# A change to a kernel

A Trainium2 kernel in raw Bass. Each change is traced through the code before it is run; then its result is given, and at the end why.

## The inputs

From the reference program:

~~~python
kernel_name = 'mk_decoder_preln_d1_seqx_r4_39f440'
~~~

The reference program's inputs, by name, type and shape:

~~~text
x: float32 [16, 128, 256]
ctx_1024: float32 [16, 128, 256]
L0_attn_W_qkv: float32 [256, 768]
L0_attn_W_proj: float32 [256, 256]
L0_attn_b_proj: float32 [256]
L0_attn_lambda_q1: float32 [8]
L0_attn_lambda_k1: float32 [8]
L0_attn_lambda_q2: float32 [8]
L0_attn_lambda_k2: float32 [8]
L0_attn_subln_w: float32 [16]
L0_xattn_Wq: float32 [256, 256]
L0_xattn_bq: float32 [256]
L0_xattn_Wk: float32 [256, 256]
L0_xattn_bk: float32 [256]
L0_xattn_Wv: float32 [256, 256]
L0_xattn_bv: float32 [256]
L0_xattn_Wf: float32 [256, 256]
L0_xattn_bf: float32 [256]
L0_ffn_router_w: float32 [256, 16]
L0_ffn_expert_bias: float32 [16]
L0_ffn_shared_w1: float32 [1, 256, 1024]
L0_ffn_shared_w2: float32 [1, 256, 1024]
L0_ffn_shared_w3: float32 [1, 1024, 256]
L0_ffn_routed_w1: float32 [16, 256, 256]
L0_ffn_routed_w2: float32 [16, 256, 256]
L0_ffn_routed_w3: float32 [16, 256, 256]
~~~

## The kernel

This version passes the check below. Parts that the changes do not touch are left out, as marked.

~~~python
from contextlib import ExitStack
import numpy as np
import concourse.bass as bass
from concourse import mybir
ALU = mybir.AluOpType
ACT = mybir.ActivationFunctionType
F32 = mybir.dt.float32
BF16 = mybir.dt.bfloat16
I32 = mybir.dt.int32
U32 = mybir.dt.uint32
AX_X = mybir.AxisListType.X
ds = bass.ds
P = 128
NB, D = 16, 256
T = NB * P
KT = D // P
H, HD = 16, 8
VD = 2 * HD
VP = 32
LAMBDA_INIT = 0.8 - 0.6 * float(np.exp(-0.3 * 12))
EPS = 1e-5
FLT_MAX = float(np.finfo(np.float32).max)
SQ_MAX = (FLT_MAX / VD) ** 0.5 * (1 - 2.0 ** -20)
SUM_MAX = FLT_MAX / VD ** 2
TEMPERATURE = 8.0
NE, RH, SH = 16, 256, 1024
NT = 2 * T // P + NE
ZT, EL = 4, 4
CB = 4
NC = NB // CB
CT = CB * P
PAIRS = [(0, 0), (1, 1), (0, 2), (1, 0), (2, 0), (0, 1)]
Q_RUNS = [(0, 0, 2), (2, 0, 3), (5, 0, 1)]
K_RUNS = [(0, 0, 3), (3, 0, 1), (4, 0, 2)]
HU = H // 2
MU = 2 * HU
MG = P // 2
FETCHES = 2 * (len(Q_RUNS) + len(K_RUNS))
STORES = 3
UNITS, LEAD = 3, 3
STEPS = 2 * NB
KQ = len(PAIRS) * HD
KM = KQ + 3
FS = SH // P
class Own:
    def __init__(self, eng, sem):
        self.eng, self.sem, self.n = eng, sem, 0
    def mark(self, ins):
        ins.then_inc(self.sem, 1)
        self.n += 1
    def settle(self):
        self.eng.wait_ge(self.sem, self.n)
def decoder_layer(nc, x, ctx_1024, W_qkv, W_proj, b_proj, lq1, lk1, lq2, lk2, subln_w,
# ... lines 54 to 56 left out
    with es:
        def sb(name, shape, dt=F32, stack=es):
            return stack.enter_context(nc.sbuf_tensor(name, shape, dt))
        def sem(name):
            return es.enter_context(nc.semaphore(name))
        ps = es.enter_context(nc.psum_tensor("ps", [P, 8, 512], F32))
        X = sb("X", [P, NB, D])
        ident = sb("ident", [P, P])
# ... lines 65 to 67 left out
        minus_half = sb("minus_half", [P, 64])
        bq_c = sb("bq_c", [P, KT])
        bk_c = sb("bk_c", [P, KT])
        sub_c = sb("sub_c", [P, 1])
        lam = sb("lam", [P, 4, HD])
        lw = sb("lw", [P, 8])
        neg_lam = sb("neg_lam", [P, 1])
        class Norm:
            def __init__(self, name, alloc, bank):
                self.st = alloc("st" + name, [P, CB, 6])
                self.mv = alloc("mv" + name, [P, CB, 2])
# ... lines 79 to 88 left out
        norm = Norm("", sb, 0)
        xT = norm.xT
        p2 = ExitStack()
        Wp = sb("Wp", [P, 2, D], F32, p2)
        WT = {n: sb("WT" + n, [P, KT, D], F32, p2) for n in ("q", "k", "v", "f")}
        Cx = sb("Cx", [P, NB, D], F32, p2)
        bp_b = sb("bp_b", [P, D], F32, p2)
        bv_b = sb("bv_b", [P, D], F32, p2)
        bf_b = sb("bf_b", [P, D], F32, p2)
        zero = sb("zero", [P, D], F32, p2)
        fits = sb("fits", [P, CB * 16], F32, p2)
# ... lines 100 to 106 left out
        Wraw = sb("Wraw", [P, 4, KT, D], F32, p1)
# ... lines 108 to 113 left out
        OT = sb("OT", [P, 2, 512], F32, s2)
# ... lines 115 to 124 left out
        def wt(name, shape):
            return wts.enter_context(nc.sbuf_tensor(name, shape, F32, side="right"))
# ... lines 127 to 129 left out
        XN = wt("XN", [P, NB, D])
# ... lines 131 to 134 left out
        s3 = ExitStack()
        On = sb("On", [P, CB * 16, VD], F32, s3)
        oT = sb("oT", [P, CB, 2, P], F32, s3)
        xc = sb("xc", [P, CB, D], F32, s3)
        cT = sb("cT", [P, KT, CT], F32, s3)
        qT = sb("qT", [P, KT, CT], F32, s3)
        kT = sb("kT", [P, KT, CT], F32, s3)
        vp = sb("vp", [P, CB, D], F32, s3)
        nm = sb("nm", [P, CB], F32, s3)
        den = sb("den", [P, CB], F32, s3)
        pr_ = sb("pr_", [P, CB, P], F32, s3)
        pT = sb("pT", [P, CB, P], F32, s3)
        coT = sb("coT", [P, CB, KT * P], F32, s3)
        fo = xc
        s3.close()
        p2.close()
# ... lines 151 to 165 left out
        both = sb("both", [P, NB, NE], F32, sr)
        before = sb("before", [P, NB + 1, NE], F32, sr)
        back = sb("back", [P, NE], F32, sr)
        ones = sb("ones", [P, P], F32, sr)
        earlier = sb("earlier", [P, P], F32, sr)
# ... lines 171 to 188 left out
        V = Own(nc.vector, sem("vector_order"))
        G = Own(nc.gpsimd, sem("gpsimd_order"))
        x_in = [sem(f"x_in{c}") for c in range(NC)]
        W_in, later_in, ctx_in = sem("W_qkv_in"), sem("later_in"), sem("ctx_in")
# ... lines 193 to 201 left out
        m_put = [sem(f"max_put{q}") for q in range(4)]
        s_done, exped, pv_done, o_turned, inverted, weighed, combined = (
            sem(n) for n in ("s_done", "exped", "pv_done", "o_turned", "inverted", "weighed", "combined"))
        wt_turned, wt_put, lam_summed, lam_exped, lam_made, wp_made = (
            sem(n) for n in ("wt_turned", "wt_put", "lam_summed", "lam_exped", "lam_made", "wp_made"))
        o_clipped, o_squared, o_summed, o_eps, o_scaled, bp_added, o_normed = (
            sem(n) for n in ("o_clipped", "o_squared", "o_summed", "o_eps", "o_scaled", "bp_added", "o_normed"))
        ctx_copied, ctx_turned, cT_put, keys_made, kT_put, vals_made, vp_put, o_made = (
            sem(n) for n in ("ctx_copied", "ctx_turned", "cT_put", "keys_made", "kT_put", "vals_made", "vp_put", "o_made"))
        x_added, ctx_added, q_made, qT_put, s_made, nm_made, p_exped, p_normed, p_turned, pT_put = (
            sem(n) for n in ("x_added", "ctx_added", "q_made", "qT_put", "s_made", "nm_made", "p_exped", "p_normed",
                             "p_turned", "pT_put"))
        co_made, coT_put, f_made, fo_put, gelued, x_done = (
            sem(n) for n in ("co_made", "coT_put", "f_made", "fo_put", "gelued", "x_done"))
        zeroed, xT_stored, XN_put = sem("x_slots_zeroed"), sem("xT_stored"), sem("XN_put")
        logits_made, logits_put, sigmoided = sem("logits_made"), sem("logits_put"), sem("sigmoided")
        xT_in = [sem(f"xT_in{c}") for c in range(NC)]
# ... lines 219 to 230 left out
        LATER = 16 * (2 + 3 + 4 + 16 + 4)
        def rows(t, c):
            return t[:, c * CB:(c + 1) * CB, :]
        def batch(s):
            return s // (2 * CB) * CB + s % CB
        def parts_of(q, part):
            return mpart[:, q, 0:6 * HU].rearrange("p (m i a h) -> p i a m h", m=2, i=3, a=2)[:, part, :, :, :]
        def attn_of(c):
            return Ob[:, c * CB:(c + 1) * CB, :, :, :, :].rearrange("p b a k i d -> p (b a k i) d")
        def wide2(v):
            return v[:, :].unsqueeze(1).to_broadcast([P, 2, D])
        def wide(v):
            return v[:, :].unsqueeze(1).to_broadcast([P, NB, NE])
        def per_token(v):
            return v.unsqueeze(2).to_broadcast([P, NB, NE])
        def flat(v):
            return v[:, :, :].rearrange("p j e -> p (j e)")
        def tensor_program():
            t = nc.tensor
            def turn(N, n):
                for j in range(CB):
                    t.wait_ge(N.normed, CB * n + j + 1)
                    if n and j == 0:
                        t.wait_ge(N.put, 2 * n)
                    for k in range(KT):
                        lo = (j % 2 * KT + k) * P
                        r = t.transpose(ps[:, N.bank + j // 2, lo:lo + P], N.xn[:, j, k * P:(k + 1) * P], ident[:, :])
                    if j % 2:
                        r.then_inc(N.turned, 1)
            def qkv(c):
                t.wait_ge(norm.put, 2 * (c + 1))
                for f in range(4):
                    if c:
                        t.wait_ge(rests, 4 * (c - 1) + f + 1)
                    for k in range(KT):
                        r = t.matmul(ps[:, 2 + f, :], Wqk[:, k, f, :, :].rearrange("p d m -> p (d m)"), xT[:, k, :],
                                     start=(k == 0), stop=(k == KT - 1))
                    r.then_inc(qk_made, 1)
                for j in range(CB):
                    if c or j >= 2:
                        t.wait_ge(vt_put, CB * c + j - 1)
                    for k in range(KT):
                        r = t.matmul(ps[:, 6 + j % 2, 0:D], xT[:, k, j * P:(j + 1) * P], Wqkv[:, k, 2 * D:3 * D],
                                     start=(k == 0), stop=(k == KT - 1))
                    r.then_inc(v_made, 1)
            def scores(s, a):
                u, lo, n = s // CB % UNITS, s % CB * P, 2 * s + a
                if a == 0:
                    t.wait_ge(packed[u], 16 * FETCHES * (s // CB // UNITS + 1))
                if n >= 2:
                    t.wait_ge(maxed, n - 1)
                for h in range(4):
                    for m in range(2):
                        at = slice(MG * m, MG * m + KQ)
                        r = t.matmul(ps[:, 2 * a + m, h * P:(h + 1) * P], Qp[u][at, 4 * a + h, lo:lo + P],
                                     Kp[u][at, 4 * a + h, lo:lo + P], start=True, stop=True, tile_position=(MG * m, 0))
                r.then_inc(scored, 1)
            def turn_max(s):
                t.wait_ge(parted, s + 1)
                if s:
                    t.wait_ge(m_copied, s)
                t.transpose(ps[:, 7, 0:P // 2].bitcast(BF16), mpart[:, s % 4, :], identb[:, :]).then_inc(m_turned, 1)
# ... lines 293 to 312 left out
                                 prob[:, n:n + 2, h * P:(h + 1) * P],
                                 start=True, stop=True, tile_position=(0, VP * h))
                r.then_inc(pv_done, 1)
            def turn_weights():
                t.wait_ge(later_in, LATER)
                for i in range(4):
                    if i == 3:
                        t.wait_ge(wt_put, 3)
                    for e in range(KT):
                        for k in range(KT):
                            r = t.transpose(ps[:, 4 + i % 3, k * D + e * P:k * D + (e + 1) * P],
                                            Wraw[:, i, e, k * P:(k + 1) * P], ident[:, :])
                    r.then_inc(wt_turned, 1)
                t.wait_ge(wt_put, 4)
            def turn_context(c):
                t.wait_ge(ctx_copied, c + 1)
                for j in range(CB):
                    for k in range(KT):
                        lo = (j % 2 * KT + k) * P
                        r = t.transpose(ps[:, 6 + j // 2, lo:lo + P], xc[:, j, k * P:(k + 1) * P], ident[:, :])
                    if j % 2:
                        r.then_inc(ctx_turned, 1)
            def project_keys(c):
                t.wait_ge(cT_put, 2 * (c + 1))
                for e in range(KT):
                    for k in range(KT):
                        r = t.matmul(ps[:, 2 + e, :], WT["k"][:, k, e * P:(e + 1) * P], cT[:, k, :],
                                     start=(k == 0), stop=(k == KT - 1))
                    r.then_inc(keys_made, 1)
            def project_queries(c):
                t.wait_ge(norm.put, 2 * (NC + c + 1))
                if c:
                    t.wait_ge(fo_put, 2 * c)
                for e in range(KT):
                    for k in range(KT):
                        r = t.matmul(ps[:, 4 + e, :], WT["q"][:, k, e * P:(e + 1) * P], xT[:, k, :],
                                     start=(k == 0), stop=(k == KT - 1))
                    r.then_inc(q_made, 1)
            def project_values(c):
                t.wait_ge(kT_put, 2 * (c + 1))
                for j in range(CB):
                    for k in range(KT):
                        r = t.matmul(ps[:, 2 + j // 2, j % 2 * D:(j % 2 + 1) * D], cT[:, k, j * P:(j + 1) * P],
                                     WT["v"][:, k, :], start=(k == 0), stop=(k == KT - 1))
                    if j % 2:
                        r.then_inc(vals_made, 1)
            def project_o(c):
                t.wait_ge(vp_put, 2 * (c + 1))
                t.wait_ge(o_normed, c + 1)
                for j in range(CB):
                    for a in range(2):
                        r = t.matmul(ps[:, 2 + j // 2, j % 2 * D:(j % 2 + 1) * D], oT[:, j, a, :], Wp[:, a, :],
                                     start=(a == 0), stop=(a == 1))
                    if j % 2:
                        r.then_inc(o_made, 1)
            def route_logits(c, bank):
                t.wait_ge(norm3.put, 2 * (c + 1))
                for j in range(CB):
                    for k in range(KT):
                        r = t.matmul(ps[:, bank, j * NE:(j + 1) * NE], norm3.xT[:, k, j * P:(j + 1) * P], Wr[:, k, :],
                                     start=(k == 0), stop=(k == KT - 1))
                r.then_inc(logits_made, 1)
            def cross(c):
                more, route = c < NC - 1, c > 0
                if more:
                    turn_context(c + 1)
                    t.wait_ge(x_added, 2 * (c + 1))
                    project_keys(c + 1)
                if c:
                    t.wait_ge(p_exped, c)
                turn(norm, NC + c)
                project_queries(c)
                if route:
                    turn(norm3, c - 1)
                t.wait_ge(qT_put, 2 * (c + 1))
                t.wait_ge(kT_put, 2 * (c + 1))
                for j in range(CB):
                    for k in range(KT):
                        r = t.matmul(ps[:, 0, j * P:(j + 1) * P], qT[:, k, j * P:(j + 1) * P],
                                     kT[:, k, j * P:(j + 1) * P], start=(k == 0), stop=(k == KT - 1))
                r.then_inc(s_made, 1)
                if route:
                    route_logits(c - 1, 1)
                if more:
                    project_values(c + 1)
                for j in range(CB):
                    t.wait_ge(p_normed, CB * c + j + 1)
                    r = t.transpose(ps[:, 4, j * P:(j + 1) * P], pr_[:, j, :], ident[:, :])
                r.then_inc(p_turned, 1)
                t.wait_ge(pT_put, c + 1)
                t.wait_ge(vp_put, 2 * (c + 1))
                for j in range(CB):
                    for e in range(KT):
                        lo = (j % 2 * KT + e) * P
                        r = t.matmul(ps[:, 6 + j // 2, lo:lo + P], vp[:, j, e * P:(e + 1) * P], pT[:, j, :],
                                     start=True, stop=True)
                    if j % 2:
                        r.then_inc(co_made, 1)
                t.wait_ge(coT_put, 2 * (c + 1))
                for j in range(CB):
                    for k in range(KT):
                        r = t.matmul(ps[:, 4 + j // 2, j % 2 * D:(j % 2 + 1) * D], coT[:, j, k * P:(k + 1) * P],
                                     WT["f"][:, k, :], start=(k == 0), stop=(k == KT - 1))
                    if j % 2:
                        r.then_inc(f_made, 1)
                if more:
                    project_o(c + 1)
            def shared_up(c, f):
                n = FS * c + f
                if f == 0:
                    t.wait_ge(xT_in[c], 16)
                if n >= 2:
                    t.wait_ge(gated, n - 1)
                for w, bank in ((W1s, 2 * (f % 2)), (W2s, 2 * (f % 2) + 1)):
                    for k in range(KT):
                        r = t.matmul(ps[:, bank, :], w[:, k, f * P:(f + 1) * P], xTs[c % 2][:, k, :],
                                     start=(k == 0), stop=(k == KT - 1))
                r.then_inc(up_made, 1)
# ... lines 431 to 490 left out
            for j in range(LEAD):
                for a in range(2):
                    scores(j, a)
                if j == 0:
                    turn_weights()
                if j >= 1:
                    t.wait_ge(identb_made, 1)
                    turn_max(j - 1)
# ... lines 499 to 515 left out
            project_values(0)
            t.wait_ge(wp_made, 1)
            project_o(0)
            t.wait_ge(router_in, 32)
            for c in range(NC):
                cross(c)
            t.wait_ge(shared_in, 48)
            t.wait_ge(fo_put, 2 * NC)
            t.wait_ge(p_exped, NC)
            shared_up(0, 0)
            shared_up(0, 1)
            t.wait_ge(coT_put, 2 * NC)
            turn(norm3, NC - 1)
            shared_up(0, 2)
            route_logits(NC - 1, 5)
# ... lines 531 to 565 left out
        def vector_program():
# ... lines 567 to 598 left out
            def split(c):
                if c < NC - 1:
                    v.wait_ge(x_in[c + 1], 16)
                    stats(norm, c + 1, c + 1)
                for f in range(4):
                    n = 4 * c + f
                    v.wait_ge(firsts, n + 1)
                    if n >= 2:
                        v.wait_ge(thirds, n - 1)
                    v.tensor_tensor(rest[:, f % 2, :], ps[:, 2 + f, :], part[:, 0, f, :], ALU.subtract).then_inc(rests, 1)
                    v.wait_ge(rests, n + 1)
                    if c and f == 0:
                        v.wait_ge(parts_stored, 16 * STORES * c)
                    v.tensor_copy(part[:, 1, f, :], rest[:, f % 2, :]).then_inc(seconds, 1)
                    if c < NC - 1 and f == 1:
                        normalize(norm, c + 1, c + 1)
            def max_of(s, a):
                if a == 0 and s >= 4:
                    v.wait_ge(parted, s - 3)
                v.wait_ge(scored, 2 * s + a + 1)
                v.tensor_reduce(nmax[:, s % 4, a, :, :], ps[:, 2 * a:2 * a + 2, :].rearrange("p m (h t) -> p m h t", h=4),
                                AX_X, ALU.max, negate=True).then_inc(maxed, 1)
# ... lines 621 to 625 left out
            def invert(s):
                v.wait_ge(o_turned, s + 1)
                v.reciprocal(rden[:, s % 2, :, :],
                             OT[:, s % 2, :].rearrange("p (a k d) -> p a k d", a=4, k=4)[:, :, :, VD]).then_inc(inverted, 1)
            def prepare_weights():
                v.wait_ge(later_in, LATER)
                for i in range(2):
                    r = v.tensor_tensor(lam[:, 2 * i, :], lam[:, 2 * i, :], lam[:, 2 * i + 1, :], ALU.mult)
                V.mark(r)
                V.settle()
                for i in range(2):
                    r = v.tensor_reduce(lw[:, i:i + 1], lam[:, 2 * i, :], AX_X, ALU.add)
                r.then_inc(lam_summed, 1)
                v.wait_ge(lam_exped, 1)
                V.mark(v.tensor_tensor(lw[:, 4:5], lw[:, 3:4], lw[:, 2:3], ALU.subtract))
                V.settle()
                v.tensor_scalar(neg_lam[:, :], lw[:, 4:5], -LAMBDA_INIT, None, ALU.add).then_inc(lam_made, 1)
                v.tensor_scalar(Wp[:, :, :], Wp[:, :, :], sub_c[:, 0:1], 1.0 - LAMBDA_INIT,
                                ALU.mult, ALU.mult).then_inc(wp_made, 1)
            def clip_o(c):
                v.wait_ge(combined, 2 * CB * (c + 1))
                V.mark(v.tensor_scalar(sq[:, :, :], attn_of(c), 1.0 / VD, SQ_MAX, ALU.mult, ALU.min))
                V.settle()
                v.tensor_scalar(sq[:, :, :], sq[:, :, :], -SQ_MAX, None, ALU.max).then_inc(o_clipped, 1)
            def sum_o(c):
                v.wait_ge(o_squared, c + 1)
# ... lines 652 to 660 left out
            def norm_o(c):
                if c:
                    v.wait_ge(o_scaled, c)
                V.mark(v.tensor_tensor(yo_[:, :], yo_[:, :], fits[:, :], ALU.mult))
                V.settle()
                V.mark(v.tensor_tensor(On[:, :, :], attn_of(c), yo_[:, :].unsqueeze(2).to_broadcast([P, 64, VD]), ALU.mult))
                V.settle()
                v.transpose(oT[:, :, :, :].rearrange("p b a t -> p (b a t)"),
                            On[:, :, :].rearrange("p b d -> p (b d)")).then_inc(o_normed, 1)
            def put_values(c):
                for i in range(2):
                    v.wait_ge(vals_made, 2 * c + i + 1)
                    v.tensor_tensor(vp[:, 2 * i:2 * i + 2, :], ps[:, 2 + i, :].rearrange("p (j d) -> p j d", j=2),
                                    wide2(bv_b), ALU.add).then_inc(vp_put, 1)
            def cross(c):
                more, route = c < NC - 1, c > 0
                for i in range(2):
                    v.wait_ge(o_made, 2 * c + i + 1)
                    v.wait_ge(bp_added, c + 1)
                    xi = X[:, c * CB + 2 * i:c * CB + 2 * i + 2, :]
                    v.tensor_tensor(xi, ps[:, 2 + i, :].rearrange("p (j d) -> p j d", j=2), xi, ALU.add).then_inc(x_added, 1)
                v.wait_ge(x_added, 2 * (c + 1))
                stats(norm, NC + c, c)
                normalize(norm, NC + c, c)
                if route:
                    v.wait_ge(x_done, 2 * c)
                    stats(norm3, c - 1, c - 1)
                if more:
                    clip_o(c + 1)
                if route:
                    if c >= 2:
                        v.wait_ge(XN_put, 16 * (c - 1))
                    normalize(norm3, c - 1, c - 1)
                if more:
                    sum_o(c + 1)
                v.wait_ge(s_made, c + 1)
                V.mark(v.tensor_reduce(nm[:, :], ps[:, 0, :].rearrange("p (j t) -> p j t", j=CB), AX_X, ALU.max, negate=True))
                V.settle()
                v.tensor_scalar(nm[:, :], nm[:, :], 1.0 / TEMPERATURE, None, ALU.mult).then_inc(nm_made, 1)
                if route:
                    v.wait_ge(logits_made, c)
                    v.tensor_copy(score[:, (c - 1) * CB:c * CB, :].rearrange("p j e -> p (j e)"),
                                  ps[:, 1, 0:CB * NE]).then_inc(logits_put, 1)
                v.wait_ge(p_exped, c + 1)
                V.mark(v.reciprocal(den[:, :], den[:, :]))
                V.settle()
                for j in range(CB):
                    v.tensor_scalar(pr_[:, j, :], pr_[:, j, :], den[:, j:j + 1], None, ALU.mult).then_inc(p_normed, 1)
                if more:
                    v.wait_ge(co_made, 2 * (c + 1))
                    put_values(c + 1)
                    norm_o(c + 1)
                for i in range(2):
                    v.wait_ge(f_made, 2 * c + i + 1)
                    v.tensor_tensor(fo[:, 2 * i:2 * i + 2, :], ps[:, 4 + i, :].rearrange("p (j d) -> p j d", j=2),
                                    wide2(bf_b), ALU.add).then_inc(fo_put, 1)
                v.wait_ge(ctx_added, c + 1)
                for i in range(2):
                    v.wait_ge(gelued, 2 * c + i + 1)
                    xi = X[:, c * CB + 2 * i:c * CB + 2 * i + 2, :]
                    v.tensor_tensor(xi, xi, fo[:, 2 * i:2 * i + 2, :], ALU.add).then_inc(x_done, 1)
            def shared_gate(c, f):
                n = FS * c + f
# ... lines 724 to 727 left out
            def shared_add(c, j):
                v.wait_ge(down_made, CB * c + j + 1)
                xj = X[:, c * CB + j, :]
                v.tensor_tensor(xj, ps[:, 4 + j, 0:D], xj, ALU.add).then_inc(shared_added, 1)
            def step(ins):
                V.mark(ins)
                V.settle()
# ... lines 735 to 789 left out
            def gate_routed(n):
                p = n % 2
                v.wait_ge(r_acted, n + 1)
                v.tensor_tensor(sa[:, p, :], sa[:, p, :], ps[:, 2 + p, RH:2 * RH], ALU.mult).then_inc(r_gated, 1)
# ... lines 794 to 799 left out
            def add_routed(c, j):
                b = c * CB + j
                v.scalar_tensor_tensor(X[:, b, :], back_to[0][:, b, :], gate[:, 0, b:b + 1], X[:, b, :],
                                       ALU.mult, ALU.add).then_inc(routed_added, 1)
                v.wait_ge(routed_added, 2 * b + 1)
                v.scalar_tensor_tensor(X[:, b, :], back_to[1][:, b, :], gate[:, 1, b:b + 1], X[:, b, :],
                                       ALU.mult, ALU.add).then_inc(routed_added, 1)
# ... lines 807 to 823 left out
                split(c)
            for j in range(LEAD):
                if j == 1:
                    prepare_weights()
                for a in range(2):
                    max_of(j, a)
            for s in range(STEPS):
# ... lines 831 to 890 left out
                add_routed(3, j)
        def scalar_program():
            a = nc.scalar
            def put_turned(N, n):
                for i in range(2):
                    a.wait_ge(N.turned, 2 * n + i + 1)
                    a.activation(N.xT[:, :, 2 * i * P:2 * (i + 1) * P].rearrange("p k (j t) -> p k j t", j=2),
                                 ps[:, N.bank + i, :].rearrange("p (j k t) -> p k j t", j=2, k=KT),
                                 ACT.Copy).then_inc(N.put, 1)
            def qkv(c):
                for f in range(4):
                    a.wait_ge(qk_made, 4 * c + f + 1)
                    if c and f == 0:
                        a.wait_ge(parts_stored, 16 * STORES * c)
                    a.activation(part[:, 0, f, :], ps[:, 2 + f, :], ACT.Copy).then_inc(firsts, 1)
                if c == 0:
                    a.wait_ge(v_ones, 1)
                for j in range(CB):
                    a.wait_ge(v_made, CB * c + j + 1)
                    a.activation(Vp[:, c * CB + j, :, 0:VD], ps[:, 6 + j % 2, 0:D].rearrange("p (h d) -> p h d", h=H),
                                 ACT.Copy).then_inc(vt_put, 1)
            def copy_max(s):
                a.wait_ge(m_turned, s + 1)
                if s >= 4:
                    a.wait_ge(m_put[s % 4], 32 * (s // 4))
                a.activation(mT[:, s % 4, :], ps[:, 7, 0:P // 2].bitcast(BF16), ACT.Copy).then_inc(m_copied, 1)
# ... lines 917 to 922 left out
            def square_o(c):
                a.wait_ge(o_clipped, c + 1)
                a.activation(sq[:, :, :], sq[:, :, :], ACT.Square).then_inc(o_squared, 1)
            def put_context(c):
                if c >= 2:
                    a.wait_ge(x_done, 2 * (c - 1))
                a.activation(xc[:, :, :], rows(Cx, c), ACT.Copy).then_inc(ctx_copied, 1)
                for i in range(2):
                    a.wait_ge(ctx_turned, 2 * c + i + 1)
                    a.activation(cT[:, :, 2 * i * P:2 * (i + 1) * P].rearrange("p k (j t) -> p k j t", j=2),
                                 ps[:, 6 + i, :].rearrange("p (j k t) -> p k j t", j=2, k=KT), ACT.Copy).then_inc(cT_put, 1)
            def put_keys(c):
                for e in range(KT):
                    a.wait_ge(keys_made, KT * c + e + 1)
                    a.activation(kT[:, e, :], ps[:, 2 + e, :], ACT.Identity, bias=bk_c[:, e:e + 1]).then_inc(kT_put, 1)
            def cross(c):
                more, route = c < NC - 1, c > 0
                if more:
                    put_context(c + 1)
                put_turned(norm, NC + c)
                if more:
                    square_o(c + 1)
                for e in range(KT):
                    a.wait_ge(q_made, KT * c + e + 1)
                    a.activation(qT[:, e, :], ps[:, 4 + e, :], ACT.Identity, bias=bq_c[:, e:e + 1]).then_inc(qT_put, 1)
                if route:
                    if c >= 2:
                        a.wait_ge(xT_stored, 16 * (c - 1))
                    put_turned(norm3, c - 1)
                a.wait_ge(s_made, c + 1)
                if more:
                    put_keys(c + 1)
                a.wait_ge(nm_made, c + 1)
                for j in range(CB):
                    r = a.activation(pr_[:, j, :], ps[:, 0, j * P:(j + 1) * P], ACT.Exp, scale=1.0 / TEMPERATURE,
                                     bias=nm[:, j:j + 1], accum_out=den[:, j:j + 1])
                r.then_inc(p_exped, 1)
                a.wait_ge(p_turned, c + 1)
                a.activation(pT[:, :, :].rearrange("p b t -> p (b t)"), ps[:, 4, :], ACT.Copy).then_inc(pT_put, 1)
                for i in range(2):
                    a.wait_ge(co_made, 2 * c + i + 1)
                    a.activation(coT[:, 2 * i:2 * i + 2, :].rearrange("p j t -> p (j t)"), ps[:, 6 + i, :],
                                 ACT.Copy).then_inc(coT_put, 1)
                a.wait_ge(fo_put, 2 * (c + 1))
                for i in range(2):
                    a.activation(fo[:, 2 * i:2 * i + 2, :], fo[:, 2 * i:2 * i + 2, :], ACT.Gelu).then_inc(gelued, 1)
            def shared_silu(c, f):
                n = FS * c + f
                a.wait_ge(up_made, n + 1)
                if n >= 2:
                    a.wait_ge(gated, n - 1)
                a.activation(sil[:, f % 2, :], ps[:, 2 * (f % 2), :], ACT.Silu).then_inc(silued, 1)
# ... lines 975 to 992 left out
            def store_y(n):
                p = n % 2
                a.wait_ge(y_put, n + 1)
                a.dma_start(y_slots[n * P:(n + 1) * P, :], yo[:, p, :]).then_inc(stored[p], 16)
            put_turned(norm, 0)
            for c in range(NC):
                qkv(c)
                if c < NC - 1:
                    put_turned(norm, c + 1)
            for i, n in enumerate(("q", "k", "v", "f")):
                a.wait_ge(wt_turned, i + 1)
                a.activation(WT[n][:, :, :], ps[:, 4 + i % 3, :].rearrange("p (k e) -> p k e", k=KT), ACT.Copy).then_inc(wt_put, 1)
            a.wait_ge(lam_summed, 1)
            a.activation(lw[:, 2:4], lw[:, 0:2], ACT.Exp).then_inc(lam_exped, 1)
            copy_max(0)
            copy_max(1)
# ... lines 1009 to 1061 left out
            def add_bias(c):
                g.tensor_tensor(rows(X, c), rows(X, c), bp_b[:, :].unsqueeze(1).to_broadcast([P, CB, D]),
                                ALU.add).then_inc(bp_added, 1)
            def split(c):
                if c < NC - 1:
                    scale(norm, c + 1)
                for f in range(4):
                    g.wait_ge(seconds, 4 * c + f + 1)
                    if c and f == 0:
                        g.wait_ge(parts_stored, 16 * STORES * c)
                    g.tensor_tensor(part[:, 2, f, :], rest[:, f % 2, :], part[:, 1, f, :], ALU.subtract).then_inc(thirds, 1)
# ... lines 1073 to 1104 left out
            def cross(c):
                scale(norm, NC + c)
                if c:
                    scale(norm3, c - 1)
                g.wait_ge(norm.normed, CB * (NC + c + 1))
                g.tensor_tensor(rows(X, c), rows(X, c), rows(Cx, c), ALU.add).then_inc(ctx_added, 1)
                if c < NC - 1:
                    scale_o(c + 1)
                    add_bias(c + 1)
# ... lines 1114 to 1168 left out
        def sync_program():
# ... lines 1170 to 1173 left out
            def later(dst, src):
                q.dma_start(dst, src).then_inc(later_in, 16)
            def row(w, n):
                return w.rearrange("(o n) -> o n", o=1).to_broadcast([P, n])
# ... lines 1178 to 1199 left out
            def route_store(c):
                q.wait_ge(norm3.put, 2 * (c + 1))
                q.dma_start(xT_all[c], norm3.xT[:, :, :]).then_inc(xT_stored, 16)
                q.dma_start(rows(XN, c), norm3.xn[:, :, :]).then_inc(XN_put, 16)
            def fetch_xT(c):
                if c >= 2:
                    q.wait_ge(up_made, FS * (c - 1))
                q.wait_ge(xT_stored, 16 * (c + 1))
                q.dma_start(xTs[c % 2][:, :, :], xT_all[c]).then_inc(xT_in[c], 16)
# ... lines 1209 to 1213 left out
            def put_out(c):
                q.wait_ge(routed_added, 2 * CB * (c + 1))
                q.dma_start(rows(ov, c), rows(X, c)).then_inc(out_stored, 16)
# ... lines 1217 to 1220 left out
            with nc.allow_non_contiguous_dma(reason="short vectors, once"):
                later(bq_c[:, :], bq.rearrange("(t p) -> p t", p=P))
                later(bk_c[:, :], bk.rearrange("(t p) -> p t", p=P))
            for dst, src in ((bp_b, b_proj), (bv_b, bv), (bf_b, bf)):
                later(dst[:, :], row(src, D))
            for i, w in enumerate((lq1, lk1, lq2, lk2)):
                later(lam[:, i, :], row(w, HD))
# ... lines 1228 to 1256 left out
            for n in range(0, NT, ZT):
                q.dma_start(x_slots[n * P:(n + ZT) * P, :].rearrange("(n p) d -> p n d", p=P),
                            zero[:, :].unsqueeze(1).to_broadcast([P, ZT, D])).then_inc(zeroed, 16)
            for c in range(NC - 1):
                route_store(c)
            q.wait_ge(qT_put, 2 * NC)
            q.wait_ge(norm.turned, 2 * 2 * NC)
            fetch_xT(0)
            fetch_xT(1)
# ... lines 1266 to 1290 left out
_INS = ['x', 'ctx_1024', 'L0_attn_W_qkv', 'L0_attn_W_proj', 'L0_attn_b_proj', 'L0_attn_lambda_q1',
# ... lines 1292 to 1295 left out
def scratch(nc):
    return [nc.dram_tensor("qk_parts", (NC, 4, 3, HD, MU, CT), BF16, kind="Internal").ap(),
            nc.dram_tensor("xT_all", (NC, P, KT, CT), F32, kind="Internal").ap(),
            nc.dram_tensor("x_slots", (NT * P, D), F32, kind="Internal").ap(),
            nc.dram_tensor("y_slots", (NT * P, D), F32, kind="Internal").ap()]
def kernel(**inputs):
# ... lines 1302 to 1305 left out
    for name in _INS:
        a = np.ascontiguousarray(inputs[name])
        arrays[f"in_{name}_dram"] = a
        args.append(nc.dram_tensor(f"in_{name}_dram", a.shape, F32, kind="ExternalInput").ap())
    args.append(nc.dram_tensor("out_0_dram", (NB, P, D), F32, kind="ExternalOutput").ap())
# ... lines 1311 to 1315 left out
~~~

## The check

Each version is built for the chip and then run in the instruction-level simulator with its race detector on. The run must end, and the outputs must be finite and agree with the reference within bounds. A version can fail by a data race, a semaphore race, a deadlock, NaN or inf, wrong values, a read of memory that it has not written, or a refusal by the build. The simulator fills memory that was never written with NaN and refuses most reads of bytes that still belong to an earlier tile.

## Change 1, to the kernel above

~~~diff
--- before.py
+++ after.py
@@ -68,6 +68,7 @@
         minus_half = sb("minus_half", [P, 64])
         bq_c = sb("bq_c", [P, KT])
         bk_c = sb("bk_c", [P, KT])
+        bv_c = sb("bv_c", [P, KT])
         sub_c = sb("sub_c", [P, 1])
         lam = sb("lam", [P, 4, HD])
         lw = sb("lw", [P, 8])
@@ -90,10 +91,12 @@
         xT = norm.xT
         p2 = ExitStack()
         Wp = sb("Wp", [P, 2, D], F32, p2)
-        WT = {n: sb("WT" + n, [P, KT, D], F32, p2) for n in ("q", "k", "v", "f")}
+        WfT, A_T, M_T = (sb(n, [P, KT, D], F32, p2) for n in ("WfT", "A_T", "M_T"))
+        kb_c = sb("kb_c", [P, KT], F32, p2)
+        lift = sb("lift", [P, KT], F32, p2)
+        bv_x = sb("bv_x", [P, KT, P], F32, p2)
         Cx = sb("Cx", [P, NB, D], F32, p2)
         bp_b = sb("bp_b", [P, D], F32, p2)
-        bv_b = sb("bv_b", [P, D], F32, p2)
         bf_b = sb("bf_b", [P, D], F32, p2)
         zero = sb("zero", [P, D], F32, p2)
         fits = sb("fits", [P, CB * 16], F32, p2)
@@ -137,14 +140,12 @@
         oT = sb("oT", [P, CB, 2, P], F32, s3)
         xc = sb("xc", [P, CB, D], F32, s3)
         cT = sb("cT", [P, KT, CT], F32, s3)
-        qT = sb("qT", [P, KT, CT], F32, s3)
         kT = sb("kT", [P, KT, CT], F32, s3)
         vp = sb("vp", [P, CB, D], F32, s3)
         nm = sb("nm", [P, CB], F32, s3)
         den = sb("den", [P, CB], F32, s3)
         pr_ = sb("pr_", [P, CB, P], F32, s3)
         pT = sb("pT", [P, CB, P], F32, s3)
-        coT = sb("coT", [P, CB, KT * P], F32, s3)
         fo = xc
         s3.close()
         p2.close()
@@ -202,17 +203,17 @@
         m_put = [sem(f"max_put{q}") for q in range(4)]
         s_done, exped, pv_done, o_turned, inverted, weighed, combined = (
             sem(n) for n in ("s_done", "exped", "pv_done", "o_turned", "inverted", "weighed", "combined"))
-        wt_turned, wt_put, lam_summed, lam_exped, lam_made, wp_made = (
-            sem(n) for n in ("wt_turned", "wt_put", "lam_summed", "lam_exped", "lam_made", "wp_made"))
+        lifted, wf_turned, wf_put, a_made, a_put, b_made, b_put, m_made, m_put_ = (
+            sem(n) for n in ("lifted", "wf_turned", "wf_put", "a_made", "a_put", "b_made", "b_put", "m_made", "m_put"))
+        lam_summed, lam_exped, lam_made, wp_made = (
+            sem(n) for n in ("lam_summed", "lam_exped", "lam_made", "wp_made"))
         o_clipped, o_squared, o_summed, o_eps, o_scaled, bp_added, o_normed = (
             sem(n) for n in ("o_clipped", "o_squared", "o_summed", "o_eps", "o_scaled", "bp_added", "o_normed"))
         ctx_copied, ctx_turned, cT_put, keys_made, kT_put, vals_made, vp_put, o_made = (
             sem(n) for n in ("ctx_copied", "ctx_turned", "cT_put", "keys_made", "kT_put", "vals_made", "vp_put", "o_made"))
-        x_added, ctx_added, q_made, qT_put, s_made, nm_made, p_exped, p_normed, p_turned, pT_put = (
-            sem(n) for n in ("x_added", "ctx_added", "q_made", "qT_put", "s_made", "nm_made", "p_exped", "p_normed",
-                             "p_turned", "pT_put"))
-        co_made, coT_put, f_made, fo_put, gelued, x_done = (
-            sem(n) for n in ("co_made", "coT_put", "f_made", "fo_put", "gelued", "x_done"))
+        x_added, ctx_added, s_made, nm_made, p_exped, p_turned, pT_put = (
+            sem(n) for n in ("x_added", "ctx_added", "s_made", "nm_made", "p_exped", "p_turned", "pT_put"))
+        f_made, fo_put, gelued, x_done = (sem(n) for n in ("f_made", "fo_put", "gelued", "x_done"))
         zeroed, xT_stored, XN_put = sem("x_slots_zeroed"), sem("xT_stored"), sem("XN_put")
         logits_made, logits_put, sigmoided = sem("logits_made"), sem("logits_put"), sem("sigmoided")
         xT_in = [sem(f"xT_in{c}") for c in range(NC)]
@@ -237,8 +238,6 @@
             return mpart[:, q, 0:6 * HU].rearrange("p (m i a h) -> p i a m h", m=2, i=3, a=2)[:, part, :, :, :]
         def attn_of(c):
             return Ob[:, c * CB:(c + 1) * CB, :, :, :, :].rearrange("p b a k i d -> p (b a k i) d")
-        def wide2(v):
-            return v[:, :].unsqueeze(1).to_broadcast([P, 2, D])
         def wide(v):
             return v[:, :].unsqueeze(1).to_broadcast([P, NB, NE])
         def per_token(v):
@@ -313,17 +312,35 @@
                                  prob[:, n:n + 2, h * P:(h + 1) * P],
                                  start=True, stop=True, tile_position=(0, VP * h))
                 r.then_inc(pv_done, 1)
-            def turn_weights():
+            def multiply_weights():
                 t.wait_ge(later_in, LATER)
-                for i in range(4):
-                    if i == 3:
-                        t.wait_ge(wt_put, 3)
+                for e in range(KT):
+                    for k in range(KT):
+                        r = t.transpose(ps[:, 4, k * D + e * P:k * D + (e + 1) * P],
+                                        Wraw[:, 3, e, k * P:(k + 1) * P], ident[:, :])
+                r.then_inc(wf_turned, 1)
+                t.wait_ge(lifted, 1)
+                for k in range(KT):
                     for e in range(KT):
-                        for k in range(KT):
-                            r = t.transpose(ps[:, 4 + i % 3, k * D + e * P:k * D + (e + 1) * P],
-                                            Wraw[:, i, e, k * P:(k + 1) * P], ident[:, :])
-                    r.then_inc(wt_turned, 1)
-                t.wait_ge(wt_put, 4)
+                        r = t.matmul(ps[:, 5, k * D:(k + 1) * D], Wraw[:, 1, e, k * P:(k + 1) * P], Wraw[:, 0, e, :],
+                                     start=(e == 0), stop=(e == KT - 1))
+                r.then_inc(a_made, 1)
+                for e in range(KT):
+                    for k in range(KT):
+                        r = t.matmul(ps[:, 6, e:e + 1], Wraw[:, 0, k, e * P:(e + 1) * P], bk_c[:, k:k + 1],
+                                     start=(k == 0), stop=(k == KT - 1))
+                t.wait_ge(wf_put, 1)
+                for e in range(KT):
+                    r = t.matmul(ps[:, 6, D:2 * D], bv_x[:, e, :], WfT[:, e, :], start=(e == 0), stop=(e == KT - 1))
+                r.then_inc(b_made, 1)
+                for k in range(KT):
+                    for e in range(KT):
+                        r = t.matmul(ps[:, 4, k * D:(k + 1) * D], Wraw[:, 2, e, k * P:(k + 1) * P], WfT[:, e, :],
+                                     start=(e == 0), stop=(e == KT - 1))
+                r.then_inc(m_made, 1)
+                t.wait_ge(a_put, 1)
+                t.wait_ge(b_put, 2)
+                t.wait_ge(m_put_, 1)
             def turn_context(c):
                 t.wait_ge(ctx_copied, c + 1)
                 for j in range(CB):
@@ -336,24 +353,15 @@
                 t.wait_ge(cT_put, 2 * (c + 1))
                 for e in range(KT):
                     for k in range(KT):
-                        r = t.matmul(ps[:, 2 + e, :], WT["k"][:, k, e * P:(e + 1) * P], cT[:, k, :],
+                        r = t.matmul(ps[:, 2 + e, :], A_T[:, k, e * P:(e + 1) * P], cT[:, k, :],
                                      start=(k == 0), stop=(k == KT - 1))
                     r.then_inc(keys_made, 1)
-            def project_queries(c):
-                t.wait_ge(norm.put, 2 * (NC + c + 1))
-                if c:
-                    t.wait_ge(fo_put, 2 * c)
-                for e in range(KT):
-                    for k in range(KT):
-                        r = t.matmul(ps[:, 4 + e, :], WT["q"][:, k, e * P:(e + 1) * P], xT[:, k, :],
-                                     start=(k == 0), stop=(k == KT - 1))
-                    r.then_inc(q_made, 1)
             def project_values(c):
                 t.wait_ge(kT_put, 2 * (c + 1))
                 for j in range(CB):
                     for k in range(KT):
                         r = t.matmul(ps[:, 2 + j // 2, j % 2 * D:(j % 2 + 1) * D], cT[:, k, j * P:(j + 1) * P],
-                                     WT["v"][:, k, :], start=(k == 0), stop=(k == KT - 1))
+                                     M_T[:, k, :], start=(k == 0), stop=(k == KT - 1))
                     if j % 2:
                         r.then_inc(vals_made, 1)
             def project_o(c):
@@ -381,38 +389,30 @@
                 if c:
                     t.wait_ge(p_exped, c)
                 turn(norm, NC + c)
-                project_queries(c)
                 if route:
                     turn(norm3, c - 1)
-                t.wait_ge(qT_put, 2 * (c + 1))
+                t.wait_ge(norm.put, 2 * (NC + c + 1))
                 t.wait_ge(kT_put, 2 * (c + 1))
                 for j in range(CB):
                     for k in range(KT):
-                        r = t.matmul(ps[:, 0, j * P:(j + 1) * P], qT[:, k, j * P:(j + 1) * P],
+                        r = t.matmul(ps[:, 0, j * P:(j + 1) * P], xT[:, k, j * P:(j + 1) * P],
                                      kT[:, k, j * P:(j + 1) * P], start=(k == 0), stop=(k == KT - 1))
                 r.then_inc(s_made, 1)
                 if route:
                     route_logits(c - 1, 1)
                 if more:
                     project_values(c + 1)
-                for j in range(CB):
-                    t.wait_ge(p_normed, CB * c + j + 1)
+                t.wait_ge(p_exped, c + 1)
+                if c:
+                    t.wait_ge(fo_put, CB * c)
+                for j in range(CB):
                     r = t.transpose(ps[:, 4, j * P:(j + 1) * P], pr_[:, j, :], ident[:, :])
                 r.then_inc(p_turned, 1)
                 t.wait_ge(pT_put, c + 1)
                 t.wait_ge(vp_put, 2 * (c + 1))
                 for j in range(CB):
-                    for e in range(KT):
-                        lo = (j % 2 * KT + e) * P
-                        r = t.matmul(ps[:, 6 + j // 2, lo:lo + P], vp[:, j, e * P:(e + 1) * P], pT[:, j, :],
-                                     start=True, stop=True)
-                    if j % 2:
-                        r.then_inc(co_made, 1)
-                t.wait_ge(coT_put, 2 * (c + 1))
-                for j in range(CB):
-                    for k in range(KT):
-                        r = t.matmul(ps[:, 4 + j // 2, j % 2 * D:(j % 2 + 1) * D], coT[:, j, k * P:(k + 1) * P],
-                                     WT["f"][:, k, :], start=(k == 0), stop=(k == KT - 1))
+                    r = t.matmul(ps[:, 4 + j // 2, j % 2 * D:(j % 2 + 1) * D], pT[:, j, :], vp[:, j, :],
+                                 start=True, stop=True)
                     if j % 2:
                         r.then_inc(f_made, 1)
                 if more:
@@ -491,8 +491,8 @@
             for j in range(LEAD):
                 for a in range(2):
                     scores(j, a)
-                if j == 0:
-                    turn_weights()
+                if j == 1:
+                    multiply_weights()
                 if j >= 1:
                     t.wait_ge(identb_made, 1)
                     turn_max(j - 1)
@@ -520,11 +520,10 @@
             for c in range(NC):
                 cross(c)
             t.wait_ge(shared_in, 48)
-            t.wait_ge(fo_put, 2 * NC)
+            t.wait_ge(fo_put, CB * NC)
             t.wait_ge(p_exped, NC)
             shared_up(0, 0)
             shared_up(0, 1)
-            t.wait_ge(coT_put, 2 * NC)
             turn(norm3, NC - 1)
             shared_up(0, 2)
             route_logits(NC - 1, 5)
@@ -642,6 +641,22 @@
                 v.tensor_scalar(neg_lam[:, :], lw[:, 4:5], -LAMBDA_INIT, None, ALU.add).then_inc(lam_made, 1)
                 v.tensor_scalar(Wp[:, :, :], Wp[:, :, :], sub_c[:, 0:1], 1.0 - LAMBDA_INIT,
                                 ALU.mult, ALU.mult).then_inc(wp_made, 1)
+            def lift_queries():
+                v.wait_ge(later_in, LATER)
+                V.mark(v.tensor_reduce(lift[:, :], Wraw[:, 0, :, :], AX_X, ALU.add))
+                V.settle()
+                V.mark(v.tensor_tensor(lift[:, :], bq_c[:, :], lift[:, :], ALU.subtract))
+                V.settle()
+                V.mark(v.tensor_scalar(lift[:, :], lift[:, :], 1.0 / D, None, ALU.mult))
+                V.settle()
+                v.tensor_copy(bv_x[:, :, :], bv_c[:, :].unsqueeze(2).to_broadcast([P, KT, P]))
+                for e in range(KT):
+                    r = v.tensor_scalar(Wraw[:, 0, e, :], Wraw[:, 0, e, :], lift[:, e:e + 1], None, ALU.add)
+                r.then_inc(lifted, 1)
+            def put_biases():
+                v.wait_ge(b_made, 1)
+                v.tensor_copy(kb_c[:, :], ps[:, 6, 0:KT]).then_inc(b_put, 1)
+                v.tensor_tensor(bf_b[:, :], ps[:, 6, D:2 * D], bf_b[:, :], ALU.add).then_inc(b_put, 1)
             def clip_o(c):
                 v.wait_ge(combined, 2 * CB * (c + 1))
                 V.mark(v.tensor_scalar(sq[:, :, :], attn_of(c), 1.0 / VD, SQ_MAX, ALU.mult, ALU.min))
@@ -670,8 +685,8 @@
             def put_values(c):
                 for i in range(2):
                     v.wait_ge(vals_made, 2 * c + i + 1)
-                    v.tensor_tensor(vp[:, 2 * i:2 * i + 2, :], ps[:, 2 + i, :].rearrange("p (j d) -> p j d", j=2),
-                                    wide2(bv_b), ALU.add).then_inc(vp_put, 1)
+                    v.tensor_copy(vp[:, 2 * i:2 * i + 2, :],
+                                  ps[:, 2 + i, :].rearrange("p (j d) -> p j d", j=2)).then_inc(vp_put, 1)
             def cross(c):
                 more, route = c < NC - 1, c > 0
                 for i in range(2):
@@ -705,15 +720,12 @@
                 V.mark(v.reciprocal(den[:, :], den[:, :]))
                 V.settle()
                 for j in range(CB):
-                    v.tensor_scalar(pr_[:, j, :], pr_[:, j, :], den[:, j:j + 1], None, ALU.mult).then_inc(p_normed, 1)
+                    v.wait_ge(f_made, 2 * c + j // 2 + 1)
+                    v.scalar_tensor_tensor(fo[:, j, :], ps[:, 4 + j // 2, j % 2 * D:(j % 2 + 1) * D], den[:, j:j + 1],
+                                           bf_b[:, :], ALU.mult, ALU.add).then_inc(fo_put, 1)
                 if more:
-                    v.wait_ge(co_made, 2 * (c + 1))
                     put_values(c + 1)
                     norm_o(c + 1)
-                for i in range(2):
-                    v.wait_ge(f_made, 2 * c + i + 1)
-                    v.tensor_tensor(fo[:, 2 * i:2 * i + 2, :], ps[:, 4 + i, :].rearrange("p (j d) -> p j d", j=2),
-                                    wide2(bf_b), ALU.add).then_inc(fo_put, 1)
                 v.wait_ge(ctx_added, c + 1)
                 for i in range(2):
                     v.wait_ge(gelued, 2 * c + i + 1)
@@ -824,6 +836,9 @@
                 split(c)
             for j in range(LEAD):
                 if j == 1:
+                    lift_queries()
+                if j == 2:
+                    put_biases()
                     prepare_weights()
                 for a in range(2):
                     max_of(j, a)
@@ -891,12 +906,12 @@
                 add_routed(3, j)
         def scalar_program():
             a = nc.scalar
-            def put_turned(N, n):
+            def put_turned(N, n, plus=0.0):
                 for i in range(2):
                     a.wait_ge(N.turned, 2 * n + i + 1)
                     a.activation(N.xT[:, :, 2 * i * P:2 * (i + 1) * P].rearrange("p k (j t) -> p k j t", j=2),
                                  ps[:, N.bank + i, :].rearrange("p (j k t) -> p k j t", j=2, k=KT),
-                                 ACT.Copy).then_inc(N.put, 1)
+                                 ACT.Copy, bias=plus).then_inc(N.put, 1)
             def qkv(c):
                 for f in range(4):
                     a.wait_ge(qk_made, 4 * c + f + 1)
@@ -934,17 +949,14 @@
             def put_keys(c):
                 for e in range(KT):
                     a.wait_ge(keys_made, KT * c + e + 1)
-                    a.activation(kT[:, e, :], ps[:, 2 + e, :], ACT.Identity, bias=bk_c[:, e:e + 1]).then_inc(kT_put, 1)
+                    a.activation(kT[:, e, :], ps[:, 2 + e, :], ACT.Identity, bias=kb_c[:, e:e + 1]).then_inc(kT_put, 1)
             def cross(c):
                 more, route = c < NC - 1, c > 0
                 if more:
                     put_context(c + 1)
-                put_turned(norm, NC + c)
+                put_turned(norm, NC + c, 1.0)
                 if more:
                     square_o(c + 1)
-                for e in range(KT):
-                    a.wait_ge(q_made, KT * c + e + 1)
-                    a.activation(qT[:, e, :], ps[:, 4 + e, :], ACT.Identity, bias=bq_c[:, e:e + 1]).then_inc(qT_put, 1)
                 if route:
                     if c >= 2:
                         a.wait_ge(xT_stored, 16 * (c - 1))
@@ -959,11 +971,7 @@
                 r.then_inc(p_exped, 1)
                 a.wait_ge(p_turned, c + 1)
                 a.activation(pT[:, :, :].rearrange("p b t -> p (b t)"), ps[:, 4, :], ACT.Copy).then_inc(pT_put, 1)
-                for i in range(2):
-                    a.wait_ge(co_made, 2 * c + i + 1)
-                    a.activation(coT[:, 2 * i:2 * i + 2, :].rearrange("p j t -> p (j t)"), ps[:, 6 + i, :],
-                                 ACT.Copy).then_inc(coT_put, 1)
-                a.wait_ge(fo_put, 2 * (c + 1))
+                a.wait_ge(fo_put, CB * (c + 1))
                 for i in range(2):
                     a.activation(fo[:, 2 * i:2 * i + 2, :], fo[:, 2 * i:2 * i + 2, :], ACT.Gelu).then_inc(gelued, 1)
             def shared_silu(c, f):
@@ -999,9 +1007,9 @@
                 qkv(c)
                 if c < NC - 1:
                     put_turned(norm, c + 1)
-            for i, n in enumerate(("q", "k", "v", "f")):
-                a.wait_ge(wt_turned, i + 1)
-                a.activation(WT[n][:, :, :], ps[:, 4 + i % 3, :].rearrange("p (k e) -> p k e", k=KT), ACT.Copy).then_inc(wt_put, 1)
+            for tile, bank, made, put in ((WfT, 4, wf_turned, wf_put), (A_T, 5, a_made, a_put), (M_T, 4, m_made, m_put_)):
+                a.wait_ge(made, 1)
+                a.activation(tile[:, :, :], ps[:, bank, :].rearrange("p (k e) -> p k e", k=KT), ACT.Copy).then_inc(put, 1)
             a.wait_ge(lam_summed, 1)
             a.activation(lw[:, 2:4], lw[:, 0:2], ACT.Exp).then_inc(lam_exped, 1)
             copy_max(0)
@@ -1221,7 +1229,8 @@
             with nc.allow_non_contiguous_dma(reason="short vectors, once"):
                 later(bq_c[:, :], bq.rearrange("(t p) -> p t", p=P))
                 later(bk_c[:, :], bk.rearrange("(t p) -> p t", p=P))
-            for dst, src in ((bp_b, b_proj), (bv_b, bv), (bf_b, bf)):
+                later(bv_c[:, :], bv.rearrange("(t p) -> p t", p=P))
+            for dst, src in ((bp_b, b_proj), (bf_b, bf)):
                 later(dst[:, :], row(src, D))
             for i, w in enumerate((lq1, lk1, lq2, lk2)):
                 later(lam[:, i, :], row(w, HD))
@@ -1259,7 +1268,7 @@
                             zero[:, :].unsqueeze(1).to_broadcast([P, ZT, D])).then_inc(zeroed, 16)
             for c in range(NC - 1):
                 route_store(c)
-            q.wait_ge(qT_put, 2 * NC)
+            q.wait_ge(s_made, NC)
             q.wait_ge(norm.turned, 2 * 2 * NC)
             fetch_xT(0)
             fetch_xT(1)
~~~

### Trace

1. Hunks in order.
- Allocation: `bv_c`, `WfT`, `A_T`, `M_T`, `kb_c`, `lift`, `bv_x` are added; `WT`, `bv_b`, `qT`, `coT` go.
- Semaphores: nine new ones; the `wt_*`, `q_made`, `qT_put`, `p_normed` and `co*` ones go.
- PE: `multiply_weights` (banks 4, 5, 6) replaces `turn_weights` and moves to j == 1.
- PE: keys use `A_T`, values `M_T`; `project_queries` goes.
- PE `cross`: scores read `xT`; transposes wait on `p_exped` and `fo_put`; one matmul `pT`·`vp` into banks 4, 5.
- PE tail: the `fo_put` count changes; the `coT_put` wait goes.
- DVE: `lift_queries`, `put_biases`; `put_values` becomes a copy; `fo` is formed with `den`; the `co_made` wait goes.
- ACT: `put_turned` gains `bias=plus`; `kb_c` as bias; three weight copies.
- SP: `bv` loads into `bv_c`; `s_made` replaces `qT_put`.

2. Space and `later_in`. Per partition, one `WT` (2 KiB) and `bv_b` (1 KiB) leave p2, and `bv_x` (1 KiB) arrives; s3 loses 8 KiB. Printed `later` calls go from 2 + 3 to 3 + 2, so `LATER` still holds. `m_put_` is named "m_put" and the list uses "max_put{q}", so the names differ.

3. Arithmetic. `normalize` is left out; rows of xn are taken to sum to zero, as a layer norm without affine gives. With lift = (bq − rowsum Wq)/D and W' = Wq + lift, W'(xn + 1) = Wq·xn + rowsum Wq + D·lift = Wq·xn + bq. `A_T[d', d]` = Σ_o Wk[o,d'] W'[o,d], `kb_c` = W'ᵀbk, so kT = W'ᵀk and (xn + 1)·kT = q·k. `M_T` = WvᵀWfᵀ, `bf_b` gains Wf·bv, and softmax rows sum to 1, so scaling by `den` after the matmul matches. The algebra holds under that assumption.

4. Accumulation in bank 6. Column 0 runs k = 0, 1, then column 1, then D:2D. Each group ends before the next `start`, and the Trainium skill, "PSUM — Partial Sum Buffer", says a start clears bits, not data. All three results survive until `put_biases` waits for `b_made`.

5. Deadlock in the lead-in? PE: scores(0), scores(1,0) needs `maxed` ≥ 1, scores(1,1) needs `maxed` ≥ 2; DVE gives both at j = 0. Then `lifted`, given by DVE at j = 1. `b_put` ≥ 2 needs DVE at j = 2, after max_of(1,·), which need `scored` 3 and 4, already issued. ACT takes `wf_turned`, `a_made`, `m_made` in PE's order. `lam_summed` comes after `put_biases`; `copy_max(0)` needs `turn_max(0)`, which follows `m_put_`. No cycle among these lines.

6. Banks in the lead-in. The `M_T` matmuls overwrite bank 4 after `t.wait_ge(wf_put, 1)`. Bank 6 was last read by ACT `qkv(3)`, which precedes the `WfT` copy on ACT, but the `bk_c` matmul comes before the `wf_put` wait; the `vt_put` waits nearby are in left-out lines. `bv_x` is written just before the instructions carrying `lifted`, on the same engine. Neither is settled as a fault from the printed lines.

7. Removed waits in PE `cross`. Banks 4, 5 are now guarded by `t.wait_ge(fo_put, CB * c)`: c = 1 needs 4, c = 3 needs 12, and DVE adds 4 per chunk. Bank 4 is rewritten after `pT_put` ≥ c + 1. `pr_` is read after `p_exped` ≥ c + 1. ACT's next Exp follows its own `p_turned` wait. `den` is rewritten by Exp(c+1) after `nm_made` c + 2, which DVE gives after the `fo` instructions and several settles. Banks 6, 7 lose the co matmuls, so the `coT_put` wait has nothing left to guard there.

8. `vp` overwrite. `put_values(c + 1)` lost `co_made`. The loop before it waits `f_made` ≥ 2c + 2 at j = 2, which marks the last matmul reading `vp`. Closed by that wait.

9. `kT` overwrite. `put_keys(c + 1)` follows `a.wait_ge(s_made, c + 1)`, unchanged. But PE's `project_keys(c+1)` fills banks 2, 3 and `project_values(c+1)` waits `kT_put` ≥ 2(c + 2): unchanged as well.

10. `xT` overwrite. The last reader of `xT` for chunk c is now the score matmul. ACT's `put_turned(norm, NC+c+1)` waits on `turned` from `turn(norm, NC+c+1)`, a later PE instruction; matmuls complete in order per "TensorE: Matmul & The Clock Gate". Closed.

11. `fo` is `xc`. DVE writes `fo[:, j]` after `f_made`, which follows `turn_context(c+1)` on PE, so the transposes have read `xc`. The next `put_context(c+2)` waits `x_done` ≥ 2(c + 1). Gelu waits `fo_put` ≥ 4(c + 1). Closed.

12. Bank 0 and bank 1. `turn(norm, NC+c)` writes banks 0, 1 after `p_exped` ≥ c. Scores write bank 0 after `norm.put` ≥ 2(NC+c+1), so both copies are done; `route_logits(c-1, 1)` follows. DVE's `logits_put` read of bank 1 in cross(c−1) precedes its `normalize(norm, NC+c)`, which `turn` waits on.

13. `turn(norm3, c − 1)`. Earlier it came after `project_queries`, hence after `norm.put` and `fo_put` ≥ 2c. Now it waits only on `norm3.normed` and `norm3.put`. The bank of norm3 is left out. The removed tail wait `coT_put` before `turn(norm3, NC − 1)` points at banks 6, 7, which ACT reads in `put_context(c+1)`; PE has passed `cT_put` ≥ 2(c + 2) in `project_keys`. For c = 3 nothing new sits there. If the bank were 4, `norm3.normed` comes from DVE's cross(c), after the `fo` reads of cross(c−1). The next writer of banks 6, 7, `turn_context(c+2)`, follows `route_logits(c−1)` with its `norm3.put` wait. At c = 0 there is no norm3. Closed either way.

14. DVE neighbours. `bf_b` is written in `put_biases` and read many settles later. The `fo` instruction has one PSUM input, one SBUF tensor and a pointer scalar, all from partition 0; `den` is settled. In `lift_queries`, `lift` is settled before use. `Wraw[:, 0]` is rewritten after its reduce has settled. `kb_c` reaches ACT via `b_put`, then PE, then `keys_made`.

15. Operand legality. `ACT.Copy` gets a float immediate `bias`; the Trainium skill, "ScalarE: Activation LUTs", allows immediate bias, and whether the builder treats Copy specially is not printed. One-column fp32 matmuls write 4-byte PSUM elements.

16. SP. `s_made` ≥ 4 marks the last read of `xT` before `fetch_xT`, as `qT_put` did for the earlier reader.

17. Weighing. No printed line gives a certain fault. The riskiest new access is DVE's overwrite of `vp` in `put_values(c + 1)`, closed by `v.wait_ge(f_made, 2 * c + j // 2 + 1)`. Remaining risks are the `bk_c` matmul into bank 6, the Copy bias and rounding in the refactored products. The version is expected to pass.

Verdict before the run: it passes the check (chance of passing: 66 in 100).

### Result

The version passed the check.

## Why change 1 passed

A near version failed with a data race:

~~~text
PsumBankConflict: PSUM bank conflict (core 0): DVE READ(ps) and the earlier PE WRITE(ps) both use PSUM bank 4, partitions 0-31, and nothing orders them: the earlier instruction is PE instruction #1496 and engine DVE is only synchronized with PE instructions through #1495.
Prior Instruction I-2007 :  PE Matmult out=[dt.float32@ps_set+2304:[[4096, 128], [1, 256]]] in=[dt.float32@vp_set+256:[[1024, 128], [1, 256]], dt.float32@pT_set+128:[[512, 128], [1, 128]]] start_tensor_calc=True stop_tensor_calc=True tile_size=(128, 128) tile_position=(0, 0)  update:S[f_made]++1
[cut]
~~~

From that version to this one:

~~~diff
--- before.py
+++ after.py
@@ -412,6 +412,8 @@
                 t.wait_ge(vp_put, 2 * (c + 1))
                 for j in range(CB):
-                    t.matmul(ps[:, 4 + j // 2, j % 2 * D:(j % 2 + 1) * D], pT[:, j, :], vp[:, j, :],
-                             start=True, stop=True).then_inc(f_made, 1)
+                    r = t.matmul(ps[:, 4 + j // 2, j % 2 * D:(j % 2 + 1) * D], pT[:, j, :], vp[:, j, :],
+                                 start=True, stop=True)
+                    if j % 2:
+                        r.then_inc(f_made, 1)
                 if more:
                     project_o(c + 1)
@@ -719,5 +721,5 @@
                 V.settle()
                 for j in range(CB):
-                    v.wait_ge(f_made, CB * c + j + 1)
+                    v.wait_ge(f_made, 2 * c + j // 2 + 1)
                     v.scalar_tensor_tensor(fo[:, j, :], ps[:, 4 + j // 2, j % 2 * D:(j % 2 + 1) * D], den[:, j:j + 1],
                                            bf_b[:, :], ALU.mult, ALU.add).then_inc(fo_put, 1)
~~~

The tightest place is VectorE's new per-block read of banks 4 and 5 in `cross`. Two blocks share a bank: j = 0 writes bank 4, columns 0:256, and j = 1 writes bank 4, columns 256:512. The Trainium skill, "PSUM — Partial Sum Buffer", states the rule: two engines on one bank × quadrant collide even at disjoint columns, so the guard goes by bank. The message applies the same rule.

The code keeps it with `if j % 2: r.then_inc(f_made, 1)` and `v.wait_ge(f_made, 2 * c + j // 2 + 1)`. The reads for j = 0, 1 need 2c + 1, given by matmul j = 1, the last write into bank 4. Those for j = 2, 3 need 2c + 2, given by matmul j = 3. While VectorE reads bank 4, TensorE writes only bank 5; while VectorE reads bank 5, TensorE waits on `vp_put` in `project_o`, or on `fo_put` after the last chunk.

The near version incremented after every matmul and waited `CB * c + j + 1`, which releases the j = 0 read after matmul j = 0 alone. The message's prior instruction I-2007 writes `ps_set+2304` = 4·512 + 256 from `vp_set+256` and `pT_set+128`: matmul j = 1. DVE had synchronized only through #1495, one short of #1496. The reader is cut from the message; it is likely the `fo[:, 0, :]` instruction.

The trace in hindsight. Steps 7, 8 and 11 carried the forecast, and step 17 quoted the deciding `f_made` wait, but for the `vp` overwrite. The shared-bank read that this wait also guards was never tested.

Step 3 rested on the left-out `normalize`, step 6 on unseen waits for bank 6, step 13 on a guessed bank for `norm3`, step 16 on unprinted allocations.

The pass settles, for the build and simulator only, the `bk_c` matmul into bank 6, `bv_x` under `lifted`, the float bias on `ACT.Copy` and the rounding of the folded products. The chip is not run.

To carry over. When a PSUM evacuation is split into per-block reads and two blocks share a bank and quadrant, check that each read waits for the last matmul into that bank and quadrant, not only for the matmul that wrote its own columns, unless the later matmul waits for the read.
